# A change to a kernel

A Trainium2 kernel in raw Bass. Each change is traced through the code before it is run; then its result is given, and at the end why.

## The inputs

The reference program's inputs, by name, type and shape:

~~~text
x: float32 [3125, 256]
src: int32 [103125]
dst: int32 [103125]
edge_attr_2: float32 [103125, 2]
edge_type_16: int32 [103125]
L0_gnn_W_forward: float32 [64, 256]
L0_gnn_W_reverse: float32 [64, 256]
L0_gnn_attn_forward: float32 [1, 4, 64]
L1_gnn_W_self: float32 [256, 256]
L1_gnn_W_neigh: float32 [256, 256]
L2_gnn_Wf: float32 [16, 256, 256]
L2_gnn_Wb: float32 [16, 256, 256]
L2_gnn_loop_weight: float32 [256, 256]
L2_gnn_forward_bias: float32 [256]
L2_gnn_backward_bias: float32 [256]
L2_gnn_self_bias: float32 [256]
L3_gnn_W_P_w: float32 [256, 128]
L3_gnn_W_P_b: float32 [128]
L3_gnn_W_pos: float32 [1, 128]
L3_gnn_q1: float32 [128, 128]
L3_gnn_k1: float32 [128, 128]
L3_gnn_v1: float32 [128, 128]
L3_gnn_ln1_s: float32 [128]
L3_gnn_ln1_b: float32 [128]
L3_gnn_q2: float32 [128, 128]
L3_gnn_k2: float32 [128, 128]
L3_gnn_v2: float32 [128, 128]
L3_gnn_ln2_s: float32 [128]
L3_gnn_ln2_b: float32 [128]
L3_gnn_inv_w: float32 [128, 256]
L3_gnn_inv_b: float32 [256]
~~~

## The kernel

This version passes the check below. Parts that the changes do not touch are left out, as marked.

~~~python
import struct
from contextlib import ExitStack
import concourse.bass as bass
from concourse import mybir
def gnn_program(nc, x, src, dst, src_real, etype, attr, wf, wr, wft, wrt, attnt, w_self, w_neigh, rel_f, rel_b, loop_w,
                bias_f, bias_b, bias_self, wp, wp_b, w_pos, q1, k1, v1, ln1_s, ln1_b, q2, k2, v2, ln2_s, ln2_b,
                inv_w, inv_b, out, layers=4):
    f32, i32 = mybir.dt.float32, mybir.dt.int32
    ALU, ACT, AX = mybir.AluOpType, mybir.ActivationFunctionType, mybir.AxisListType
    P = 128
    N, C = 3125, 256
    NP = x.shape[0]
    NB = NP // P
# ... lines 14 to 43 left out
    with ctx:
# ... lines 45 to 49 left out
        def sem(name):
            if name not in sems:
                sems[name] = ctx.enter_context(nc.semaphore(name))
            return sems[name]
        def after(eng, name, value):
            if not (isinstance(value, int) and value <= 0):
                eng.wait_ge(sem(name), value)
# ... lines 57 to 75 left out
        acc = sb("acc", [P, 6600])
# ... lines 77 to 80 left out
        xts = sb("xts", [P, 5, 256])
# ... lines 82 to 84 left out
        ident = sb("ident", [P, P])
# ... lines 86 to 107 left out
        ps = ctx.enter_context(nc.psum_tensor("ps", [P, 8, 512], f32))
# ... lines 109 to 126 left out
        key_i = acc[:, 0:EC].bitcast(i32)
        kb_i = acc[:, EC:2 * EC].bitcast(i32)
        other_i = acc[:, 3 * EC:4 * EC].bitcast(i32)
        etype_i = acc[:, 4 * EC:5 * EC].bitcast(i32)
        prod = acc[:, 5 * EC:6 * EC]
# ... lines 132 to 134 left out
        scratch_gd = [acc[:, i * EC:(i + 1) * EC] for i in (2, 3, 4, 6)]
# ... lines 136 to 164 left out
        tab1 = acc[:, 0:5 * 512]
# ... lines 166 to 189 left out
        decoded.append(xts[:, 1:5, :].rearrange("p a b -> p (a b)")[:, 0:T].bitcast(i32))
# ... lines 191 to 255 left out
        def adder(dve, s, block, n, width, before=None):
            of_tile = tile_blocks(block, n, mybir.EngineType.DVE)
            sums, adds = G // SUMS[s], G // ADDS[s]
            def add(k):
# ... lines 260 to 266 left out
                added = nc.vector.tensor_tensor(acc[:, bass.ds(b * width, width)], acc[:, bass.ds(b * width, width)],
# ... lines 268 to 313 left out
        def dense_act(act, s):
            src_sb, width, _ = DENSE[s]
            def stage_block(it, j):
                nc.scalar.activation(xs[:, j, 0:width], src_sb[:, bass.ds((5 * it + j) * width, width)],
                                     ACT.Copy).then_inc(sem("block_xs"), 1)
            def body(it, more=True):
                for j in range(5):
                    after(act, "block_out", first[s] + 5 * it + j - 4)
                    after(act, "block_tr", first[s] + 5 * it + j + 1)
                    nc.scalar.activation(xts[:, j, 0:width], ps[:, j % 2, 0:width], ACT.Copy)\
# ... lines 324 to 326 left out
                if s == "d0":
                    for j in range(5):
                        after(act, "block_out", first[s] + 5 * it + j + 1)
                        nc.scalar.activation(
                            node_sc[:, bass.ds(5 * it + j, 1), :, :].rearrange("p b w a -> p (b w) a"),
                            ps[:, 2 + j, 0:2 * ROW0].rearrange("p (w c) -> p w c", w=2)[:, :, F0:ROW0], ACT.Copy)\
                            .then_inc(sem("d0_sc"), 1)
                        nc.scalar.activation(tab0[:, bass.ds((5 * it + j) * (2 * ROW0), 2 * ROW0)], ps[:, 2 + j, 0:2 * ROW0],
                                             ACT.Copy).then_inc(sem("block_ev"), 1)
# ... lines 336 to 342 left out
        def dense_pe(pe, s, weights):
            _, width, wide = DENSE[s]
            kin = width // P
            def product(it, j):
                after(pe, "block_xt", first[s] + 5 * it + j + 1)
                after(pe, "block_ev", first[s] + 5 * it + j - 4)
                for k in range(kin):
                    last = nc.tensor.matmul(ps[:, 2 + j, 0:wide], xts[:, j, k * P:(k + 1) * P],
                                            weights[:, k, 0:wide], start=(k == 0), stop=(k == kin - 1))
                last.then_inc(sem("block_out"), 1)
            def body(it):
                for j in range(5):
                    after(pe, "block_xs", first[s] + 5 * it + j + 1)
                    after(pe, "block_xt", first[s] + 5 * it + j - (1 if j else 0))
                    for k in range(kin):
                        last = nc.tensor.transpose(ps[:, j % 2, k * P:(k + 1) * P], xs[:, j, k * P:(k + 1) * P],
                                                   ident[:, :])
# ... lines 360 to 568 left out
        def all_max_dve(dve, name, out, link):
# ... lines 570 to 572 left out
            link(nc.vector.tensor_scalar(small[0:HEADS, 16:16 + HEADS], ident[0:HEADS, 0:HEADS], small[0:HEADS, 8:9], None, ALU.mult))
# ... lines 574 to 576 left out
        def all_max_pe(pe, name):
            pe.wait_ge(sem("all_max"), ALL_MAX[name])
            nc.tensor.transpose(ps[0:HEADS, 7, 0:P], small[:, 0:HEADS], ident[:, :]).then_inc(sem("all_max_rows"), 1)
# ... lines 580 to 584 left out
        def e0_act(act, s):
            def reverse(n, h):
                after(act, of(s, "e0_ms"), n - R + 1)
                after(act, of(s, f"rows_ready{h}"), gathered(s, n, h))
                for k in range(G):
                    last = nc.scalar.activation(lin0[:, h, k, :], rows4[:, h, k, ROW0:2 * ROW0], ACT.Copy,
                                                scale=slots_d[:, bass.ds(n * (G * KD) + (k * KD + 4), 1)])
                last.then_inc(sem(of(s, "e0_reverse")), 1)
            def exponents(n, h):
# ... lines 594 to 598 left out
                for k in range(G):
                    for a in range(HEADS_DVE, HEADS):
                        last = nc.scalar.activation(msgA[:, h, k, a * F0:(a + 1) * F0], ms0[:, h, k, 0:F0], ACT.Copy,
# ... lines 602 to 631 left out
                nc.vector.tensor_tensor(ms0[:, h, :, :], rows4[:, h, :, 0:ROW0], bc(rec[:, :, 3:4], [P, G, ROW0]), ALU.mult)
                add(0)
                after(dve, of(s, "e0_reverse"), n + 1)
                dve.drain()
                nc.vector.tensor_tensor(ms0[:, h, :, :], ms0[:, h, :, :], lin0[:, h, :, :], ALU.add)\
                    .then_inc(sem(of(s, "e0_ms")), 1)
                if s == "e0":
                    nc.vector.tensor_tensor(rec[:, :, 2], rec[:, :, 2], tile_block[:, bass.ds(n * G, G)], ALU.subtract)
                after(dve, of(s, "e0_ms"), n + 1)
                own = ms0[:, h, :, F0:ROW0]
                raw = raw0.rearrange("p (g a) -> p g a", a=HEADS)
                nc.vector.scalar_tensor_tensor(raw, own, 0.2, own, ALU.mult, ALU.max)
                add(1)
                dve.drain()
                nc.vector.tensor_tensor(sc0[:, h, :].rearrange("p (g a) -> p g a", a=HEADS), raw,
                                        bc(shift.unsqueeze(1), [P, G, HEADS]), ALU.subtract).then_inc(sem(of(s, "e0_scores")), 1)
                after(dve, of(s, "group_sum"), n - R + 1)
                places = bc(rec[:, :, 2:3], [P, G, P])
                heres = bc(iota[:, :].unsqueeze(1), [P, G, P])
                nc.vector.tensor_tensor(onehot[:, h, 0:G // 2, :], heres[:, 0:G // 2, :], places[:, 0:G // 2, :], ALU.is_equal)
                add(2)
                nc.vector.tensor_tensor(onehot[:, h, G // 2:G, :], heres[:, G // 2:G, :], places[:, G // 2:G, :], ALU.is_equal)
                if h == R - 1:
                    dve.drain()
                    nc.vector.tensor_tensor(max0[:, :], max0[:, :], sc0.rearrange("p r w -> p (r w)"), ALU.max)
                add(3)
            def finish():
                weighted(NG - 1, (NG - 1) % R)
                add_group(dve, s, block_d, NG - 2, W0D)
                add_group(dve, s, block_d, NG - 1, W0D)
                dve.wait_ge(sem(of(s, "group_added")), NG)
            return step, finish
        CHUNKS = [(0, 2), (2, 5), (5, 10), (10, 15), (15, 20), (20, 25)]
        CHUNK_OF = [c for c, (a, b) in enumerate(CHUNKS) for _ in range(a, b)]
        STARTS = {a: c for c, (a, b) in enumerate(CHUNKS)}
        LASTS = {b - 1: c for c, (a, b) in enumerate(CHUNKS)}
        STRETCH = {"t2": 0, "t3": 1, "t4": 2}
        NORMED = {"t0": 0, "t1": 1, "t2": 2, "t3": 3, "t4": 4, "t5": 0}
        def tr(s, name):
            return ("t5_" if s == "t5" else "t_") + name
        def per_norm(s, value):
            return NB * NORMED[s] + value
        def per_block(s, value):
            return NB * STRETCH[s] + value
        def per_chunk(s, value):
            return len(CHUNKS) * NORMED[s] + value
        def slots_after(lag):
            steps = []
            for m in range(NB):
                steps.append(max(CHUNKS[CHUNK_OF[m]][1] - 1 + lag, steps[-1] + 1 if steps else 0))
            return {step: m for m, step in enumerate(steps)}
        chain = [0]
        def done(ins):
            chain[0] += 1
            ins.then_inc(sem("vector"), 1)
            return chain[0]
        def link(ins):
            nc.vector.wait_ge(sem("vector"), done(ins))
        OUT_BANKS = 6
        def out_bank(m):
            return 2 + m % OUT_BANKS
        def first_norm_dve(dve, o0, den, link):
            for c, (a, b) in enumerate(CHUNKS):
                part, x_part = o0[:, a:b, :], x3[:, a:b, :]
                link(nc.vector.tensor_tensor(part.rearrange("p b (a f) -> p b a f", f=F0), part.rearrange("p b (a f) -> p b a f", f=F0),
                                             bc(den[:, a:b, :].unsqueeze(3), [P, b - a, HEADS, F0]), ALU.mult))
                link(nc.vector.tensor_tensor(x_part, x_part, part, ALU.add))
                stats = [stats_block("t0", m, x_of(m)) for m in range(a, b)]
                if c > 0:
                    scale_chunk(dve, "t0", c - 1)
                for m in range(a, b):
                    mean_block(dve, "t0", m, stats[m - a])
            scale_chunk(dve, "t0", len(CHUNKS) - 1)
        def top_rows_dve(dve):
            ops = [0]
            def step(ins):
                ins.then_inc(sem("d1_top"), 1)
                ops[0] += 1
                return ops[0]
            for i in range(0, NB, 2):
                pair = range(i, min(i + 2, NB))
# ... lines 713 to 719 stand in the diff
                    for m in pair:
                        after(dve, "d1_top", last.get(m, 0))
                        dve.nop(nofuse=True)
                        last[m] = step(nc.vector.max(top8[:, m % 2 * 2 + r % 2, :], left[m]))
                    for m in pair:
                        after(dve, "d1_top", last[m])
                        dve.nop(nofuse=True)
                        last[m] = step(nc.vector.match_replace(work[m], top8[:, m % 2 * 2 + r % 2, :], left[m], LOWEST))
                        left[m] = work[m]
                for m in pair:
                    after(dve, "d1_top", last[m])
                    if m // 5 > 1 and m % 5 < 2:
                        after(dve, f"top_stored{m // 5 % 2}", 16 * (m // 10))
                    nc.vector.scalar_tensor_tensor(tab1[:, m % 10 * C:(m % 10 + 1) * C], left[m], LOWEST,
                                                   ps[:, out_bank(m), C:2 * C], ALU.is_equal, ALU.mult).then_inc(sem("block_ev"), 1)
        def top_rows_act(act):
            def turned(m):
# ... lines 737 to 742 stand in the diff
                for m in range(a, b):
# ... lines 744 to 751 stand in the diff
                after(pe, "d1_xt", m - 1)
                for k in range(2):
                    last = nc.tensor.transpose(ps[:, m % 2, k * P:(k + 1) * P], x_of(m)[:, k * P:(k + 1) * P], ident[:, :])
                last.then_inc(sem("d1_turned"), 1)
            def product(m):
                after(pe, "d1_xt", m + 1)
                if m >= OUT_BANKS:
# ... lines 759 to 765 stand in the diff
                    turn(m)
                if m > 0:
                    product(m - 1)
        SLOT2, SLOT3 = slots_after(3), slots_after(2)
        STEPS2, STEPS3 = max(SLOT2) + 4, max(SLOT3) + 4
        def moments_in(store):
            return (store[:, 0:NB * 6].rearrange("p (b w) -> p b w", w=6), store[:, NB * 6:NB * 8].rearrange("p (b w) -> p b w", w=2),
                    store[:, NB * 8:NB * 9], store[:, NB * 9:NB * 10], store[:, NB * 10:NB * 11])
        MOMENTS = {"t0": moments_in(moments), "t1": moments_in(moments), "t2": moments_in(moments), "t3": moments_in(moments), "t4": moments_in(moments), "t5": moments_in(big1)}
        def stats_block(s, m, src):
            stat6, _, _, _, _ = MOMENTS[s]
            return done(nc.vector.bn_stats(stat6[:, m, :], src))
        def mean_block(dve, s, m, stats):
            stat6, mean_var, _, _, _ = MOMENTS[s]
            after(dve, "vector", stats)
            nc.vector.bn_aggr(mean_var[:, m, :], stat6[:, m, :]).then_inc(sem(tr(s, "mean")), 1)
        def root_chunk(act, s, c, eps):
            a, b = CHUNKS[c]
            _, mean_var, std, _, _ = MOMENTS[s]
            after(act, tr(s, "mean"), per_norm(s, b))
            nc.scalar.activation(std[:, a:b], mean_var[:, a:b, 1], ACT.Sqrt, bias=eps).then_inc(sem(tr(s, "root")), 1)
        def scale_chunk(dve, s, c):
            a, b = CHUNKS[c]
            _, mean_var, std, rstd, shifted = MOMENTS[s]
            after(dve, tr(s, "root"), per_chunk(s, c + 1))
            link(nc.vector.reciprocal(rstd[:, a:b], std[:, a:b]))
            nc.vector.scalar_tensor_tensor(shifted[:, a:b], mean_var[:, a:b, 0], -1.0, rstd[:, a:b], ALU.mult, ALU.mult)\
                .then_inc(sem(tr(s, "scale")), 1)
        def norm_block(act, s, m, dst, src):
            _, _, _, rstd, shifted = MOMENTS[s]
            after(act, tr(s, "scale"), per_chunk(s, CHUNK_OF[m] + 1))
            nc.scalar.activation(dst, src, ACT.Identity, bias=shifted[:, m:m + 1], scale=rstd[:, m:m + 1])\
                .then_inc(sem(tr(s, "normed")), 1)
        def x_of(m):
            return x_sb[:, m * C:(m + 1) * C]
        def emb_of(m):
            return emb[:, m * D:(m + 1) * D]
        def kv_of(m):
            return big1[:, m * 2 * D:(m + 1) * 2 * D]
        def q_of(m):
            return q_sb[:, m * D:(m + 1) * D]
        def xt_of(m, k):
            return xts[:, m % 5, k * P:(k + 1) * P]
        def embt_of(m):
            return xs[:, m % 5, 0:P]
        XT_BANK, ET_BANK, Q_BANK, KV_BANK, Y_BANK = [0, 1], [2, 3], [4, 5], [6, 7], [2, 3, 4, 5]
        def kv_act(act, s, m):
            after(act, tr(s, "kv"), per_block(s, m + 1))
            nc.scalar.activation(kv_of(m), ps[:, KV_BANK[m % 2], 0:2 * D], ACT.Copy).then_inc(sem(tr(s, "tabled")), 1)
        def project_pe(pe, s, m, weights):
            after(pe, tr(s, "embt"), per_block(s, m + 1))
            after(pe, tr(s, "q_out"), per_block(s, m - 1))
            nc.tensor.matmul(ps[:, Q_BANK[m % 2], 0:D], embt_of(m), weights[:, 0:D], start=True, stop=True)\
                .then_inc(sem(tr(s, "q")), 1)
            after(pe, tr(s, "tabled"), per_block(s, m - 1))
            nc.tensor.matmul(ps[:, KV_BANK[m % 2], 0:2 * D], embt_of(m), weights[:, D:3 * D], start=True, stop=True)\
                .then_inc(sem(tr(s, "kv")), 1)
        def clear_sums(pool, ready):
            pool.wait_ge(sem(ready), NB)
            pool.memset(acc[:, 0:NB * W3], 0.0).then_inc(sem("acc_zero"), 1)
        UNITS = [tuple(range(m, min(m + 2, NB))) for m in range(0, NB, 2)]
        UNIT_AT = {step: UNITS[m // 2] for step, m in SLOT2.items() if m in (UNITS[m // 2][-1],)}
        TURN_BANK = [5, 6, 7]
        def project_out(dve, q, m, s):
            g = m // 5
            slot = (s * (NB // 5) + g) % 2
            after(dve, "pf_mm", NB * q + m + 1)
            if m % 5 == 0:
                if isinstance(q, int):
                    after(dve, f"pf_stored{slot}", 32 * ((q * (NB // 5) + g) // 2))
                else:
                    after(dve, f"pf_stored{slot}", (q - s) * (16 * (NB // 5)) + 32 * ((s * (NB // 5) + g) // 2))
            nc.vector.tensor_tensor(
                projtab[:, slot, m % 5, :].rearrange("p (r c) -> p r c", r=2),
                ps[:, m % 5, :].rearrange("p (r c) -> p r c", r=2),
                bc(bias[:, 1, :].unsqueeze(1), [P, 2, C]), ALU.add).then_inc(sem("pf_ev"), 1)
        def project_in(pe, q, m, s):
            after(pe, "pf_ev", NB * q + m - 4)
            for k in range(2):
                last = nc.tensor.matmul(ps[:, m % 5, :], xt_all[:, k, m * P:(m + 1) * P], wring[:, s, k, :],
                                        start=(k == 0), stop=(k == 1))
            last.then_inc(sem("pf_mm"), 1)
        def relate_dve(dve):
            a1 = acc[:, 0:NB * C].rearrange("p (b w) -> p b w", w=C)
# ... lines 850 to 853 left out
            for s in range(STEPS2):
                if s < NB:
                    nc.vector.scalar_tensor_tensor(x_of(s), a1[:, s, 0:C], share[:, s:s + 1], x_of(s), ALU.mult, ALU.add)\
                        .then_inc(sem("t1_x"), 1)
                if 0 <= s - 1 < NB:
                    after(dve, "t1_x", s)
                    stats[s - 1] = stats_block("t1", s - 1, x_of(s - 1))
# ... lines 861 to 866 left out
        def relate_act(act):
            def turned(u):
                after(act, "xt_turned", u[-1] + 1)
                nc.scalar.activation(xt_all[:, :, u[0] * P:(u[-1] + 1) * P].rearrange("p k (i n) -> p i k n", n=P),
                                     ps[:, TURN_BANK[u[0] // 2 % 3], 0:len(u) * C].rearrange("p (i k n) -> p i k n", k=2, n=P),
                                     ACT.Copy).then_inc(sem("xt_all"), len(u))
            for s in range(STEPS2):
                if s - 2 in LASTS:
                    root_chunk(act, "t1", LASTS[s - 2], EPS5)
                if s in SLOT2:
                    norm_block(act, "t1", SLOT2[s], x_of(SLOT2[s]), x_of(SLOT2[s]))
                if s - 1 in UNIT_AT:
                    turned(UNIT_AT[s - 1])
        def relate_pe(pe):
            def turn(m):
                after(pe, tr("t1", "normed"), per_norm("t1", m + 1))
                after(pe, "xt_all", m // 2 * 2 - 4)
                for k in range(2):
                    last = nc.tensor.transpose(ps[:, TURN_BANK[m // 2 % 3], (m % 2 * 2 + k) * P:(m % 2 * 2 + k + 1) * P],
                                               x_of(m)[:, k * P:(k + 1) * P], ident[:, :])
# ... lines 887 to 896 left out
        def self_pe(pe, m):
            bank = SELF_BANK
            after(pe, "self_out", m)
            nc.tensor.matmul(ps[:, bank, 0:C], ident[:, :], x_of(m), start=True, stop=False)
# ... lines 901 to 903 left out
        def self_act(act, m):
            after(act, "self_mm", m + 1)
            nc.scalar.activation(x_of(m), ps[:, SELF_BANK, 0:C], ACT.Copy).then_inc(sem("self_out"), 1)
# ... lines 907 to 917 left out
        def enter_dve(dve):
            a2 = acc[:, 0:NB * (C + 1)].rearrange("p (b w) -> p b w", w=C + 1)
# ... lines 920 to 932 left out
            for s in range(STEPS2):
                if s < NB:
                    nc.vector.scalar_tensor_tensor(x_of(s), a2[:, s, 0:C], share[:, s:s + 1], x_of(s), ALU.mult, ALU.add)\
                        .then_inc(sem("t2_x"), 1)
                if 0 <= s - 1 < NB:
                    after(dve, "t2_x", s)
                    stats[s - 1] = stats_block("t2", s - 1, x_of(s - 1))
# ... lines 940 to 947 left out
        def enter_act(act):
            def turned(m):
                after(act, tr("t2", "x_t"), per_block("t2", m + 1))
                after(act, "t2_p", m - 4)
                nc.scalar.activation(xts[:, m % 5, :], ps[:, XT_BANK[m % 2], 0:C], ACT.Copy).then_inc(sem("t2_xt"), 1)
# ... lines 953 to 957 left out
            for s in range(STEPS2):
                if s - 2 in LASTS:
                    root_chunk(act, "t2", LASTS[s - 2], EPS5)
                if s in SLOT2:
                    norm_block(act, "t2", SLOT2[s], x_of(SLOT2[s]), x_of(SLOT2[s]))
# ... lines 963 to 968 left out
        def enter_pe(pe):
            def turn(m):
                after(pe, tr("t2", "normed"), per_norm("t2", m + 1))
                after(pe, "t2_xt", m - 1)
                for k in range(2):
                    last = nc.tensor.transpose(ps[:, XT_BANK[m % 2], k * P:(k + 1) * P], x_of(m)[:, k * P:(k + 1) * P], ident[:, :])
# ... lines 975 to 981 left out
            def project(m):
                after(pe, tr("t2", "embt"), per_block("t2", m + 1))
                after(pe, tr("t2", "q_out"), per_block("t2", m - 1))
                nc.tensor.transpose(ps[:, Q_BANK[m % 2], 0:D], embt_of(m), ident[:, :])
# ... lines 986 to 997 left out
        a3 = acc[:, 0:NB * W3].rearrange("p (b w) -> p b w", w=W3)
# ... lines 999 to 1054 left out
        def turn_emb(pe, s, m):
            after(pe, tr(s, "normed"), per_norm(s, m + 1))
            after(pe, tr(s, "embt"), per_block(s, m - 1))
            nc.tensor.transpose(ps[:, XT_BANK[m % 2], 0:P], emb_of(m), ident[:, :]).then_inc(sem(tr(s, "x_t")), 1)
# ... lines 1059 to 1066 left out
        def leave_dve(dve):
            s = "t4"
            stats, shares = {}, {0: shares_chunk(dve, 0)}
            for n in range(LAST_STEPS):
# ... lines 1071 to 1081 left out
                if n - 3 in SLOT3:
                    after(dve, "t5_x", SLOT3[n - 3] + 1)
                    stats["x", SLOT3[n - 3]] = stats_block("t5", SLOT3[n - 3], x_of(SLOT3[n - 3]))
# ... lines 1085 to 1088 left out
        def leave_act(act):
# ... lines 1090 to 1095 left out
            def summed(m):
                after(act, "t5_y", m + 1)
                nc.scalar.activation(x_of(m), ps[:, Y_BANK[m % 4], 0:C], ACT.Copy).then_inc(sem("t5_x"), 1)
# ... lines 1099 to 1103 left out
            for n in range(LAST_STEPS):
# ... lines 1105 to 1114 left out
                if n in done:
                    norm_block(act, "t5", done[n], x_of(done[n]), x_of(done[n]))
        def leave_pe(pe):
            def result(m):
                after(pe, tr("t4", "embt"), per_block("t4", m + 1))
                after(pe, "t5_x", m - 3)
                nc.tensor.matmul(ps[:, Y_BANK[m % 4], 0:C], ident[:, :], x_of(m), start=True, stop=False)
# ... lines 1122 to 1137 left out
        def att_act(act, s):
            start = NG * ATTENTIONS.index(s)
            def transposed(n, h):
                after(act, "att_tr", start + n + 1)
                nc.scalar.activation(oneT[:, h, :, :], ps[:, h % 2, :].rearrange("p (g e) -> p g e", g=G), ACT.Copy)\
# ... lines 1143 to 1155 left out
        def att_pe(pe, s):
            start = NG * ATTENTIONS.index(s)
            def transposes(n, h):
                after(pe, "tile_onehot", onehots0[s] + n + 1)
                after(pe, "att_oneT", start + n - 1)
                for k in range(G):
                    last = nc.tensor.transpose(ps[:, h % 2, k * P:(k + 1) * P], onehot[:, h, k, :], ident[:, :])
# ... lines 1163 to 1367 left out
        def _(pool):
            pool.iota(iota_i[:, :], [[1, P]], base=0, channel_multiplier=0).then_inc(sem("iota"), 1)
            pool.iota(iota_t_i, [[1, T]], base=0, channel_multiplier=0).then_inc(sem("iota"), 1)
            pool.memset(ident[:, :], 0.0).then_inc(sem("consts"), 1)
# ... lines 1372 to 1375 left out
            pool.affine_select(out=ident[:, :], in_=ident[:, :], compare_op=ALU.not_equal, fill=1.0, base=0,
# ... lines 1377 to 1424 left out
        def _(act):
            act.wait_ge(sem("w0_scores"), 1)
            for k in range(2):
                nc.scalar.activation(wring[:, 0, k, F0:ROW0], ps[:, 2, k * HEADS:(k + 1) * HEADS], ACT.Copy)
                last = nc.scalar.activation(wring[:, 0, k, ROW0 + F0:2 * ROW0], ps[:, 2, (2 + k) * HEADS:(3 + k) * HEADS], ACT.Copy)
# ... lines 1430 to 1441 left out
            if layers > 2:
                relate_act(act)
                def pb_xt(m, q):
                    if q == PAIRS // 2:
                        after(act, "pb_mm", m * PAIRS)
                        nc.scalar.activation(xts[:, 0, :].rearrange("p (k n) -> p k n", k=2), xt_all[:, :, bass.ds(m * P, P)],
                                             ACT.Copy).then_inc(sem("pb_xt"), 1)
                groups_beside(act, lambda n, h: None, pb_xt)
                act.wait_ge(sem("loop_loaded"), 16 * 3)
                nc.scalar.activation(w_loop, w_loop, ACT.Copy, scale=2.0).then_inc(sem("loop_twice"), 1)
# ... lines 1452 to 1462 left out
        def _(dve):
# ... lines 1464 to 1480 left out
            link(nc.vector.tensor_reduce(falls[:, 0:1], prod[:, 0:EC - 1], AX.X, ALU.max))
            link(nc.vector.tensor_tensor(falls[:, 0:1], falls[:, 0:1], falls[:, 1:2], ALU.add))
            for b in range(BINS):
                count_bin(dve, b)
            dve.wait_ge(sem("gd_count"), BINS)
            dve.wait_ge(sem("gs_filled"), 16)
            link(nc.vector.tensor_copy(iota_t, iota_t_i))
            sort_tiles(dve, link)
            both = attr_sb.rearrange("p (f w) -> p w f", w=2)
            link(nc.vector.tensor_reduce(small[:, 0:2], both, AX.X, ALU.max))
            link(nc.vector.tensor_reduce(small[:, 2:4], both, AX.X, ALU.min))
            dve.sem_inc(sem("attr_ranged"), 1)
            dve.wait_ge(sem("sort_blocks"), 1)
            link(nc.vector.tensor_copy(unsorted[:, 0:1], ps[0:1, 0, FALLS:FALLS + 1]))
            link(nc.vector.tensor_scalar(in_order[:, 0:1], ps[0:1, 0, FALLS:FALLS + 1], 0.0, None, ALU.is_equal))
            first_f = rows[0:1, :, :].rearrange("p a b -> p (a b)")[:, 2 * EC:2 * EC + T]
            for half in range(2):
                link(nc.vector.tensor_scalar(first_f[:, half * (T // 2):(half + 1) * (T // 2)], ps[0:1, 6 + half, 0:T // 2],
                                             float(-OFF), in_order[:, 0:1], ALU.add, ALU.mult))
            link(nc.vector.scalar_tensor_tensor(first_f, iota_t[0:1, :], float(P), first_f, ALU.mult, ALU.add))
            link(nc.vector.tensor_scalar(tile_first, first_f, float(OFF), None, ALU.add))
            dve.sem_inc(sem("gd_known"), 1)
            blocks_of_tiles(dve, link)
            ranking = nc.vector.value_load(unsorted[0:1, 0:1])
            with dve.If(ranking != 0):
                with dve.Fori(0, BINS) as b:
                    rank_bin(dve, b, sem("gd_rank"))
                nc.vector.tensor_copy(row_d, scratch_gd[3]).then_inc(sem("gd_rows"), 1)
                dve.wait_ge(sem("gd_rows"), 1)
            link(nc.vector.tensor_scalar(small[:, 2:4], small[:, 2:4], -1.0, None, ALU.mult))
            all_max_dve(dve, "ranges", ranges, link)
            link(nc.vector.tensor_scalar(low, ranges, -1.0, None, ALU.mult))
            dve.wait_ge(sem("gd_recorded"), 16)
            dve.wait_ge(sem("gd_scattered"), 1)
            dve.wait_ge(sem("d0_sc"), NB)
            part = [small[:, 32 + 100 * w:32 + 100 * w + NB * HEADS].rearrange("p (b a) -> p b a", a=HEADS) for w in range(2)]
            for w in range(2):
                f_or_r = node_sc[:, :, w, :]
                link(nc.vector.tensor_scalar(part[w], f_or_r, ranges[:, w:w + 1], None, ALU.mult))
                link(nc.vector.scalar_tensor_tensor(part[w], f_or_r, low[:, 2 + w:3 + w], part[w], ALU.mult, ALU.max))
            link(nc.vector.tensor_tensor(part[0], part[0], part[1], ALU.add))
            link(nc.vector.tensor_reduce(small[:, 0:HEADS], part[0].rearrange("p b a -> p a b"), AX.X, ALU.max))
            link(nc.vector.scalar_tensor_tensor(small[:, 0:HEADS], small[:, 0:HEADS], 0.2, small[:, 0:HEADS], ALU.mult, ALU.max))
            all_max_dve(dve, "bound", shift, link)
            link(nc.vector.memset(max0[:, :], LOWEST))
            link(nc.vector.memset(acc[:, :], 0.0))
            dve.wait_ge(sem("table_stored"), TABLE_STORED["d0"])
            link(nc.vector.memset(msgA[:, :, :, W0:W0D], 1.0))
            step, finish = e0_dve(dve, "e0")
            groups(dve, step)
            finish()
            link(nc.vector.tensor_reduce(small[:, 0:HEADS], max0[:, :].rearrange("p (g a) -> p a g", a=HEADS), AX.X, ALU.max))
            all_max_dve(dve, "top", under, link)
            link(nc.vector.tensor_reduce(small[:, 8:9], under, AX.X, ALU.min))
            link(nc.vector.tensor_scalar(again[0:1, 0:1], small[0:1, 8:9], -FAR, None, ALU.is_lt))
            dve.sem_inc(sem("e0_known"), 1)
            once_more = nc.vector.value_load(again[0:1, 0:1])
            with dve.If(once_more != 0):
                nc.vector.memset(acc[:, :], 0.0).then_inc(sem("again_ready"), 1)
                nc.vector.tensor_tensor(shift, shift, under, ALU.add).then_inc(sem("again_ready"), 1)
                dve.wait_ge(sem("again_ready"), 2)
                nc.vector.memset(under, 0.0).then_inc(sem("again_ready"), 1)
                dve.wait_ge(sem("again_ready"), 3)
                step, finish = e0_dve(dve, AGAIN)
                groups(dve, step)
                finish()
            dve.sem_inc(sem("e0_under"), 1)
            dve.sem_inc(sem("e0_done"), 1)
            a0 = acc[:, 0:NB * W0D].rearrange("p (b w) -> p b w", w=W0D)
            den = small[:, 128:128 + NB * HEADS].rearrange("p (b a) -> p b a", a=HEADS)
            dve.wait_ge(sem("e0_eps"), 1)
            link(nc.vector.tensor_scalar(eps0, eps0, 1e-10, None, ALU.mult))
            link(nc.vector.tensor_tensor(den, a0[:, :, HEADS * F0:W0], bc(eps0.unsqueeze(1), [P, NB, HEADS]), ALU.add))
            link(nc.vector.reciprocal(den, den))
            o0 = a0[:, :, 0:HEADS * F0]
            first_norm_dve(dve, o0, den, link)
            deg = small[:, 128:128 + NB]
            link(nc.vector.tensor_copy(deg.unsqueeze(2), a0[:, :, W0:W0D]))
            if layers > 1:
                top_rows_dve(dve)
# ... lines 1561 to 1569 stand in the diff
                def group(n, h, begin=plain, end=plain):
                    next_one_hot(dve, "e1", slots_d, KD, n + AHEAD)
                    add = adder(dve, "e1", block_d, n, C)
                    begin(n)
                    for k in range(G - 1):
                        add(k)
                    end(n)
                    add(G - 1)
                for n in range(AHEAD):
                    next_one_hot(dve, "e1", slots_d, KD, n)
                for n in range(R):
                    group(n, n)
                for i in range(SORT_IT):
                    for h in range(R):
                        if h < 3:
                            group(i * R + (R + h), h, lambda n: top_of(dve, h), lambda n: less_top(dve, h))
                        else:
                            group(i * R + (R + h), h)
                            dve.drain()
                            nc.vector.tensor_copy(kept[:, bass.ds(i * 24, 24)].rearrange("p (r w) -> p r w", r=3), top8[:, 0:3, :])
                n = R * (SORT_IT + 1)
                dve.drain()
                group(n, n % R)
                pure_chunks(dve, link)
                group(n + 1, (n + 1) % R)
                mixed_chunks(dve, link)
                n += 2
                for k in range(NSG // 8):
                    group(n, n % R, lambda n: top_of(dve, 0), lambda n: less_top(dve, 0))
                    nc.vector.tensor_copy(singles[:, k * 8:k * 8 + 8], top8[:, 0, :])
                    n += 1
                dve.drain()
                while n + 2 < COUNTED:
                    group(n, n % R)
                    n += 1
                group(n, n % R)
                single_bins(dve, link)
                group(n + 1, (n + 1) % R)
                count_codes(dve, bin_c, eq_c, cnt_c, NCH, link)
                group(n + 2, (n + 2) % R)
                count_codes(dve, bin_s, eq_s, cnt_s, NSG, link)
                link(nc.vector.scalar_tensor_tensor(cnt[:, 0:NB], cnt_c[:, 0:NB], float(CHUNK), cnt_s[:, 0:NB], ALU.mult, ALU.add))
                dve.sem_inc(sem("sort_counted"), 1)
                assert n + 2 == COUNTED
                for m in range(COUNTED + 1, COUNTED + 4):
                    group(m, m % R)
                code_tables(dve, link)
                group(COUNTED + 4, (COUNTED + 4) % R)
                group(COUNTED + 5, (COUNTED + 5) % R)
                dve.wait_ge(sem("sort_tends"), 2)
                link(nc.vector.tensor_tensor(tend[0:NB, 1:2], tend[0:NB, 0:1], ps[0:NB, 6, 0:1], ALU.add))
                nc.vector.tensor_scalar(ge_s[0:NB - 1, :], iota_t[0:NB - 1, :], tend[0:NB - 1, 1:2], None, ALU.is_ge)\
                    .then_inc(sem("sort_ge"), 1)
                group(COUNTED + 6, (COUNTED + 6) % R)
                dve.wait_ge(sem("gs_trash"), 2)
                code_rows(dve, bin_c, eq_c, tab_c, upto, look_c, pos_c, junk_c, to_c, NCH, link)
                dve.sem_inc(sem("gs_rows"), 1)
                group(COUNTED + 7, (COUNTED + 7) % R)
                code_rows(dve, bin_s, eq_s, tab_s, iota[:, 0:NSG], look_s, pos_s, junk_s, to_s, NSG, link)
                dve.sem_inc(sem("gs_rows"), 1)
                group(COUNTED + 8, (COUNTED + 8) % R)
                dve.wait_ge(sem("sort_blocks"), 3)
                for half in range(2):
                    link(nc.vector.tensor_copy(block_s[0:1, half * (T // 2):(half + 1) * (T // 2)], ps[0:1, 6 + half, 0:T // 2]))
                rest = -(-(COUNTED + 9) // R)
                for m in range(COUNTED + 9, rest * R):
                    group(m, m % R)
                for i in range(rest, NG // R):
                    for h in range(R):
                        group(i * R + h, h)
                dve.wait_ge(sem("group_added"), adds0["e1"] + NG)
            def mean_add(a, dg):
                link(nc.vector.tensor_scalar(small[:, 160:160 + NB], dg, 1.0, None, ALU.max))
                link(nc.vector.reciprocal(small[:, 160:160 + NB], small[:, 160:160 + NB]))
                link(nc.vector.tensor_tensor(a, a, bc(small[:, 160:160 + NB].unsqueeze(2), [P, NB, C]), ALU.mult))
                link(nc.vector.tensor_tensor(x3, x3, a, ALU.add))
            if layers > 2:
                dve.wait_ge(sem("pf_bias"), 16)
                relate_dve(dve)
                def pairs(q, s):
# ... lines 1650 to 1656 left out
                link(nc.vector.memset(acc[:, :], 0.0))
# ... lines 1658 to 1686 left out
                mean_add(acc[:, 0:NB * C].rearrange("p (b w) -> p b w", w=C), deg)
                link(nc.vector.memset(acc[:, :], 0.0))
# ... lines 1689 to 1707 left out
        def _(pe):
# ... lines 1709 to 1754 left out
            if layers > 2:
# ... lines 1756 to 1766 left out
                for k in range(-(-T // P)):
                    wide = min(P, T - k * P)
                    last = nc.tensor.transpose(ps[:, 5 + k // 4, k % 4 * P:k % 4 * P + wide], codes_t[0:wide, k, :],
                                               ident[0:wide, 0:wide])
                last.then_inc(sem("codes_turned"), 1)
                def pb(m, q):
# ... lines 1773 to 1779 left out
                    for k in range(2):
                        last = nc.tensor.matmul(ps[:, 4 + q % 4, :], xts[:, 0, k * P:(k + 1) * P], rel_res[2 * q + k],
# ... lines 1782 to 1838 left out
~~~

## The check

Each version is built for the chip and then run in the instruction-level simulator with its race detector on. The run must end, and the outputs must be finite and agree with the reference within bounds. A version can fail by a data race, a semaphore race, a deadlock, NaN or inf, wrong values, a read of memory that it has not written, or a refusal by the build. The simulator fills memory that was never written with NaN and refuses most reads of bytes that still belong to an earlier tile.

## Change 1, to the kernel above

~~~diff
--- before.py
+++ after.py
@@ -713,7 +713,6 @@
                 left, last = {}, {}
                 for m in pair:
                     after(dve, "d1_out", m + 1)
-                    nc.vector.tensor_tensor(x_of(m), x_of(m), ps[:, out_bank(m), 0:C], ALU.add)
                     left[m] = ps[:, out_bank(m), C:2 * C]
                 for r in range(MAXK // 8):
                     work = {m: msg[:, (m % 2 * 2 + r % 2) * C:(m % 2 * 2 + r % 2 + 1) * C] for m in pair}
@@ -737,6 +736,9 @@
                 after(act, "d1_turned", m + 1)
                 after(act, "d1_out", m - 4)
                 nc.scalar.activation(xts[:, m % 5, :], ps[:, m % 2, 0:C], ACT.Copy).then_inc(sem("d1_xt"), 1)
+            def kept_x(m):
+                after(act, "d1_out", m + 1)
+                nc.scalar.activation(x_of(m), ps[:, out_bank(m), 0:C], ACT.Copy).then_inc(sem("d1_kept"), 1)
             ahead = {1: (0, 1), 2: (2, 3), 3: (4,)}
             for c, (a, b) in enumerate(CHUNKS):
                 root_chunk(act, "t0", c, EPS5)
@@ -744,8 +746,13 @@
                     norm_block(act, "t0", m, x_of(m), x_of(m))
                 for m in ahead.get(c, ()):
                     turned(m)
+                if c == 4:
+                    kept_x(0)
             for m in range(5, NB):
                 turned(m)
+                kept_x(m - 4)
+            for m in range(NB - 4, NB):
+                kept_x(m)
         def top_rows_pe(pe):
             def turn(m):
                 after(pe, tr("t0", "normed"), per_norm("t0", m + 1))
@@ -759,7 +766,10 @@
                     after(pe, "block_ev", first["d1"] + m - OUT_BANKS + 1)
                 for k in range(2):
                     last = nc.tensor.matmul(ps[:, out_bank(m), :], xts[:, m % 5, k * P:(k + 1) * P], wring[:, 0, k, :],
-                                            start=(k == 0), stop=(k == 1))
+                                            start=(k == 0), stop=False)
+                for k in range(2):
+                    last = nc.tensor.matmul(ps[:, out_bank(m), k * P:(k + 1) * P], xts[:, m % 5, k * P:(k + 1) * P], ident[:, :],
+                                            start=False, stop=(k == 1))
                 last.then_inc(sem("d1_out"), 1)
             for m in range(NB + 1):
                 if m < NB:
@@ -1561,9 +1571,10 @@
                 dve.wait_ge(sem("block_ev"), first["d1"] + NB)
                 nc.vector.memset(rows[:, :, C:C + 1], 1.0).then_inc(sem("ones_col"), 1)
                 link(nc.vector.tensor_copy(here_sum, iota[:, :]))
+                link(nc.vector.memset(acc[:, 10 * C:6600], 0.0))
                 for h in range(2):
                     dve.wait_ge(sem(f"top_stored{h}"), TOP_STORED[h])
-                link(nc.vector.memset(acc[:, :], 0.0))
+                link(nc.vector.memset(acc[:, 0:10 * C], 0.0))
                 pack_codes(dve, link)
                 def plain(n):
                     return None
~~~

### Trace

1. The diff, hunk by hunk.
 - `top_rows_dve`: drops the DVE add into `x_of(m)` that read `ps[:, out_bank(m), 0:C]`.
 - `top_rows_act`: adds `kept_x(m)`, which waits `d1_out` >= m+1, copies `ps[:, out_bank(m), 0:C]` to `x_of(m)` on ACT and increments the new `d1_kept`.
 - Its issue points: m=0 after chunk 4, m-4 after each `turned(m)` for m=5..24, then 21..24 as a tail.
 - `top_rows_pe`: the two wide matmuls no longer stop; two 128-column matmuls against `ident` follow, `start=False`, into columns 0:256 of the same bank.
 - Entry of e1 on DVE: the memset of `acc` is split at column 10*C, and the upper part moves before the `top_stored` waits.

2. Does the identity product give x? The stationary operand is `xts[:, m % 5, k*P:(k+1)*P]`, the transposed block k of x. Its transpose times `ident` is x's columns k*128..k*128+127, and the output slice is those same columns. The first matmul has `start=(k == 0)` over all 512 columns, so the later ones accumulate. Columns 0:256 become x@W + x, which is what the removed add produced; columns 256:512 keep only the product. `last.then_inc` still gives one `d1_out` per m. No stopping matmul writes columns 256:512, but the Trainium skill (PSUM page) states that `last_mm` has no observable effect on hardware. Values are right.

3. Is the xts slot held long enough? `turned(m)` waits `d1_out` >= m-4. For m=5 that is 1, so product 0, identity matmuls included, is finished before slot 0 is overwritten. For m=24 it is 20, so product 19 has left slot 4. This closes.

4. Can the new ACT waits deadlock? PE runs turn(0), turn(1), product(0), turn(2), product(1) and so on. `kept_x(0)` needs product(0), which needs `d1_xt` >= 1; `ahead[1]` supplies blocks 0 and 1 well before chunk 4. For m=5, ACT issues `turned(5)` and then `kept_x(1)`; turn(5) stands after product(3) on PE, so product(1) is already issued. Product(6) waits on `block_ev` from DVE, whose last `scale_chunk` needs `root_chunk` 5; ACT reaches that after `kept_x(0)`, which needs nothing from DVE. In the tail, `kept_x(24)` needs product(24), which needs `turned(24)`, issued earlier. No cycle appears.

5. Is a bank reused before ACT has read it, inside d1? Product(m) overwrites the bank of m-6. It waits `block_ev` for DVE's use and `d1_xt` >= m+1. ACT order is `kept_x(m-6)`, `turned(m-1)`, `kept_x(m-5)`, `turned(m)`. For m=6: `kept_x(0)`, `turned(5)`, `kept_x(1)`, `turned(6)`. For m=24, `kept_x(18)` precedes `turned(23)`. The ACT queue is strict FIFO, and the passing code already signals a run of activations by its last one in `reverse`, so the increment of `turned(m)` covers the older read. Inside d1 this closes, though only through that chain.

6. What orders ACT's read of a bank against DVE's reads of it? `kept_x(m)` starts on `d1_out` >= m+1. DVE, also after `d1_out` >= m+1, runs `nc.vector.max(..., left[m])` with `left[m] = ps[:, out_bank(m), C:2 * C]`, then `match_replace`, and later `scalar_tensor_tensor` on the same columns. For m=5 both use bank 7, all 128 partitions, ACT on columns 0:256 and DVE on 256:512. Neither waits for the other: DVE's loop names `d1_out`, `d1_top` and `top_stored`, never `d1_kept`, and ACT does not wait on `block_ev` here. The PSUM page says that two engines on one bank and quadrant collide even with disjoint columns, reads against reads included. Before the change all the readers were on DVE. This is an unordered bank conflict; whether the detector counts read against read is not printed.

7. Who waits for the last copies? No line in the diff waits on `d1_kept`, and unchanged lines cannot name a new semaphore. `turned(24)` is the last `d1_xt` increment; after it come `kept_x(20)` and the tail 21..24. So product(24) proves only copies up to 19. Blocks 20..24 lie in banks 4, 5, 6, 7 and 2.

8. Does anything after d1 cover those five? On DVE, e1 opens with `dve.wait_ge(sem("block_ev"), first["d1"] + NB)`, now incremented in d1 by DVE's own scalar_tensor_tensor. That says nothing of ACT. PE's later writes to PSUM could rely on DVE's finished reads, which formerly covered both halves of a bank and now cover only columns 256:512. Next, `relate_dve` reads and rewrites `x_of(s)`, for s=20..24 too; formerly the earlier writer was DVE itself, and now it is ACT. The printed path to it waits `group_added` and `pf_bias`. An activation in e1 that increments something on DVE's path would close this by queue order; the lines of the scalar section just before `relate_act` are left out. On the printed lines nothing closes it.

9. Is x_of(m) overwritten too early? `norm_block` on ACT feeds turn(m), then `d1_xt`, product(m), `d1_out` and `kept_x(m)`. Both the old write and the transposes' reads are ordered before the copy. `stats_block` for t0 came before `norm_block` through `mean`, `root` and `scale`. This closes.

10. Is the split memset safe? `tab1 = acc[:, 0:5 * 512]` is columns 0:2560, and 10*C is 2560, so the early part misses what the stores read. The degree copy out of `acc` is linked on DVE before. Both parts together cover 0:6600.

11. Operand legality: ACT may read PSUM and write SBUF, and each matmul output stays in one 2 KiB bank. Nothing here points to a refusal.

12. Weighing: values, deadlock and the memset close. Two orderings remain open: ACT against DVE in the same bank for each block, and the final five copies against later PE and DVE uses, with `d1_kept` waited on nowhere. The first is certain to be unordered; the second could be closed by unprinted ACT work. The forecast is a data race, most likely reported as a bank conflict or as an unordered access to a bank or x block from the tail.

Verdict before the run: it fails with a data race (chance of passing: 29 in 100).

### Result

The version failed with a data race.

~~~text
PsumBankConflict: PSUM bank conflict (core 0): DVE READ(ps) and the earlier Activation READ(ps) both use PSUM bank 3, partitions 0-31, and nothing orders them: the earlier instruction is Activation instruction #2848 and engine DVE is only synchronized with Activation instructions through #2841.
Prior Instruction I-38674 : ACT Activation wait:S[d1_out]>=2 out=[dt.float32@x_sb_set+256:[[6400, 128], [1, 256]]] in=[dt.float32@ps_set+1536:[[4096, 128], [1, 256]], 0, 1, 0] func=ActivationFunctionType.Copy  update:S[d1_kept]++1
Current Instruction I-66249 : DVE Max out=[dt.float32@top8_set+16:[[32, 128], [1, 8]]] in=[dt.float32@ps_set+1792:[[4096, 128], [1, 256]]]  update:S[d1_top]++1
~~~

## Trying a fix

Step 6 found it: Activation #2848 is `kept_x(1)`, reading bank 3 columns 0:256; DVE's Max for block 1 reads columns 256:512 there. DVE is synchronized only through Activation #2841. Waiting on `d1_kept` orders every pair and also closes steps 7 and 8's tail.

~~~diff
--- before.py
+++ after.py
@@ -713,5 +713,5 @@
                 left, last = {}, {}
                 for m in pair:
-                    after(dve, "d1_out", m + 1)
+                    after(dve, "d1_kept", m + 1)
                     left[m] = ps[:, out_bank(m), C:2 * C]
                 for r in range(MAXK // 8):
~~~

`d1_kept` >= m+1 follows `d1_out` >= m+1 through ACT, so DVE is ordered after both the product and the copy; `block_ev` then carries that order to bank reuse and to later uses of x. The new wait closes no cycle: product(p) needs at most `kept_x(p-5)`, which ACT issues before `turned(p)`. What remains is a fault the first one hid, perhaps at the unstopped columns or the earlier memset. Chance of passing: 84 in 100.

The patched version passed the check.

The run confirms that the patch cures the reported conflict, with no second fault shown; the patched version was not run on a chip. All 25 copies stay on ACT. What it gives up is the overlap of `kept_x(m)` with the top-k on that block, and the first `Max` of a pair now also waits for the second block's copy.

## Why change 1 failed

The Trainium skill's PSUM page decides the case: two engines may not access one bank and quadrant at once, two reads included. Before the change DVE's single queue kept these reads apart.

A chip would be harmed if the reads overlap: the page measures `PSUM_COLLISION` and wrong data for ScalarE-read with VectorE-read.

The trace in hindsight. The forecast was right. Step 6 decided it, and the result settles its doubt whether read against read counts. A false phrase stands in step 4: `kept_x(0)` "needs nothing from DVE". It needs product(0), hence `normed` blocks and DVE's `scale_chunk` 0; that dependency was already met by the `norm_block` calls earlier in ACT's queue, so the finding stands. Step 12's "for each block" is also too wide. `kept_x(0)` stands before `root_chunk` 5 in ACT's queue, and DVE's last `scale_chunk` waits for that root before the top-k loop, so block 0 was ordered. That fits the message, which names block 1: from `root_chunk` 5, five `norm_block` calls, `turned(5)` and `kept_x(1)` follow, seven instructions, as from #2841 to #2848. Step 8's open tail rested on left-out lines. Whether the failing version had that second fault is not shown, but in the patched version DVE's last `block_ev` follows `d1_kept` 25, so DVE's later work and whatever waits on that count follow copies 20..24 too. PE's next writes to those banks stand in left-out lines, so for them only the passing run speaks. Step 5's completion claim was inferred from FIFO order; in the patched version, `block_ev` orders bank reuse as well.

To carry over. When one reader of a PSUM bank moves to another engine, check that a wait, in either direction, orders its accesses against those of the engine left behind wherever both touch the same bank and quadrant, even where both only read and their columns are disjoint.
